# A change to a kernel

A Trainium2 kernel in raw Bass. Each change is traced through the code before it is run; then its result is given, and at the end why.

## The inputs

From the reference program:

~~~python
kernel_name = 'mk_seq_preln_d4_jaxref_r8_1ccb7e'
~~~

The reference program's inputs, by name, type and shape:

~~~text
L0_attn_x: float32 [8, 256, 128]
L0_attn_q_w: float32 [128, 128]
L0_attn_q_b: float32 [128]
L0_attn_k_w: float32 [128, 128]
L0_attn_k_b: float32 [128]
L0_attn_v_w: float32 [128, 128]
L0_attn_v_b: float32 [128]
L0_attn_o_w: float32 [128, 128]
L0_attn_o_b: float32 [128]
L0_ffn_w_gate: float32 [352, 128]
L0_ffn_w_up: float32 [352, 128]
L0_ffn_w_down: float32 [128, 352]
L1_attn_W_in: float32 [4, 512, 128]
L1_attn_conv_w: float32 [4, 256, 4]
L1_attn_conv_b: float32 [4, 256]
L1_attn_W_x: float32 [4, 40, 256]
L1_attn_W_dt: float32 [4, 256, 8]
L1_attn_b_dt: float32 [4, 256]
L1_attn_A_log: float32 [4, 256, 16]
L1_attn_Dp: float32 [4, 256]
L1_attn_W_out: float32 [4, 128, 256]
L1_attn_ln_w: float32 [4, 128]
L1_attn_ln_b: float32 [4, 128]
L1_ffn_w1_w: float32 [512, 128]
L1_ffn_w1_s: float32 [512]
L1_ffn_w2_w: float32 [512, 128]
L1_ffn_w2_s: float32 [512]
L1_ffn_h1_w: float32 [512, 512]
L1_ffn_h1_s: float32 [512]
L1_ffn_h2_w: float32 [512, 512]
L1_ffn_h2_s: float32 [512]
L1_ffn_w3_w: float32 [128, 512]
L1_ffn_w3_s: float32 [128]
L2_attn_w_attn: float32 [384, 128]
L2_attn_w_proj: float32 [128, 128]
L2_ffn_gate_w: float32 [8, 128]
L2_ffn_gate_b: float32 [8]
L2_ffn_w1: float32 [8, 512, 128]
L2_ffn_b1: float32 [8, 512]
L2_ffn_w2: float32 [8, 128, 512]
L2_ffn_b2: float32 [8, 128]
L3_attn_A_param: float32 [128]
L3_attn_B_vec: float32 [128]
L3_attn_C_vec: float32 [128]
L3_attn_D_vec: float32 [128]
L3_attn_W_proj: float32 [128, 128]
L3_attn_b_proj: float32 [128]
L3_attn_gamma: float32 [128]
L3_attn_beta: float32 [128]
L3_ffn_W_up: float32 [512, 128]
L3_ffn_W_down: float32 [128, 512]
L3_ffn_W_q: float32 [512, 128]
L3_ffn_keys: float32 [4, 64, 2, 64]
L3_ffn_down_embed: float32 [512, 128]
L3_ffn_up_embed: float32 [512, 128]
~~~

## The kernel

This version passes the check below. Parts that the changes do not touch are left out, as marked.

~~~python
from contextlib import ExitStack
import numpy as np
import concourse.bass as bass
from concourse import mybir
F32 = mybir.dt.float32
BF16 = mybir.dt.bfloat16
I32 = mybir.dt.int32
U32 = mybir.dt.uint32
ALU = mybir.AluOpType
ACT = mybir.ActivationFunctionType
AX = mybir.AxisListType
CH = 256
NB = 8
# ... lines 14 to 38 left out
    at, out = 0, {}
# ... lines 40 to 63 left out
def bc(a, *shape):
    return a.broadcast_to([128, *shape])
# ... lines 66 to 82 left out
        self.mem, self.size, self.at = mem, size, 0
# ... lines 84 to 102 left out
        before = self.place[-1] if self.place else {k: {"": 0} for k in self.sems}
# ... lines 104 to 110 left out
    def at(self, job, eng, name):
        return self.place[job][eng][name] if Line.listed else 1
# ... lines 113 to 130 left out
    def tick(self, name, on=None, by=1):
        at = self.here[on or self.eng]
        if not self.listed:
            assert name not in at, name
            at[name] = max(at.values()) + by
        assert name in at
        return by
# ... lines 138 to 142 left out
    dve = act = pool = sp = pe
ORDER = {
    "sp":
        "uf3s8f3s8f3s8f2sfs7f3s8f3s8f3s8f3s8f3sas2a2s5a4f2a2sb2afsabs6b3f3sbs7b4a6f3as3asas4fa2f2sas3as2abasab2sb3f3bs7b4s"
        "b3f2bs4bs4fs2f2sfs5f2s2fs6f2afs8ba3f3a2s5a3s3a3f2s3b3s2fs3b2fbf2sbs5b4a2s2fa5sf2as3as4a4b3abfa2bfs7bsbfb8sbsf3s6f"
        "a3s2as2fsa2fsa4sasasfs3f2s2b2s2b2ab2f3sbsbs4b3s2a3ba4f3s8a2f3as8a2b5af3as7b3sb3ab3f3sb2s8f2s2fs5a12b11aba13b3a2"
        "b13cabd",
    "pe":
        "a23u2abab13ab2abab6a2baba3bfbfbf2afasb3aba5ba3bafa2faf3sbab3a3b2sab2fab3abafb2sfsf3sbfb2fab2abfabf3bs2ba6sbfa6bf"
        "a2fbfafsfasa3ba4sab2fba4fsbsf2bfafsfa2sfbf2bf2bsb8sb2sfb6fasfbfbf2sb2fa3f3s2f2asfsbaba3baf2a3b2fbaf2bsa4b2asfabab"
        "a2fsfabfa2fbfbasa3ba3ba3sbafab2afbabfasa3fbafbasfab2a2ba3babsabfb3a2bfbafsbfbfsbabfababsabfba2sa3ba2bfa2b2afbabaf"
        "afa2fsb3ab4ab5sbfabababsafafsfafabfb4sb4fb2a2b3f2a4f2bfas2aba3b2absfa2b4a8faf2bfbfa2s2b2ababa3basa4b2a2fb3f2ab2fa"
        "fs2bab3fb5sb2a2bfabab3fab2fb2a2sbfabfsfba4sfba2ba3f2bf2sfasb4a4b3sabfa2bf2afafbafas2a2baba3babasabafb2afbafa2fbaf"
        "absfb2a2bababsa2ba2b2abab3a2bsbfa2ba2ba2bfa2fababfsfabfsbab2aba3ba2bsbab2fb2ab2fb3fbabf2abafa2b3asab5sa2b8sfa4ba"
        "f2bf2sfa4babsba2b2a2babsa2fa3baba3f2b4afafsa2faba2sa3b2a3bab2a2sabfa2b2afafb2sfafafa2bsab4sbfbasaba2fbasfa2fbfbf"
        "a2bsbafb3a2fbafbafafbsbfsb2a3bab3a2sbfba3bsbf2b4fafbfasb5abab3sab2fb4fbsfbfsf2a2b4ab3safb7f2a6bf2afbsa2sba4b2sab2"
        "fbabasa3b2a3b2ababsba6baba2sb2faba4ba2baba2b2aba3ba3bababa2b2a2ba2ba4baba2b2aba2b2abab3ab3ab3ababa2ba2ba4bababa3b"
        "aba2b4ab6ab8abcb12c3ba4bc2b2dab4d3cd2ba2cbd2c2b2ca2bad3",
    "dve":
        "a8u3ba3b7uaua2ua5b3a2fbfb2a7b5fb2fs3fs5b5sb2s3fs9fsfsfasasas7fa3fsf2s8asba4sfs4ababs3b2a2bfa2sa3fs2fs6bsbsb3fs8fs"
        "f2sbsbas8a2b2fbfababaf2sb2s10afs10fs2f2s9aba2f2baf2s2fbs14fa2bfb2fsfsafabsasab2sb2s6fb2s7a2f3bs3a3b2as2bs4fs10fs"
        "f2as3a2b2as6b3fbs2fs2f2s13fbf3bsbs3bs8asasasfasas2a2sfs2f2s11afa7fas3af2b2sa2s8a6ba2basfs2ba2sab2s4a2fb2f2ba7fb2s"
        "bs4b2s2bs2b2fsbs3bs2b7fbsas2abafbfbsafa2b2s4b7as5a2fa2fs2fsfa2s8abas3b2afsasb3fs5f2s6bsb4a2fs2b2s3ba3fafbfs2bsbs8"
        "fs6asfa2f2s3b2as3b4fs11f3s7b3s2bfs4a2s2fa2f2as2a2s8a2fa7sas2as2bafsbf2sfab2a8bs3basa2bfs3a2s4asababab6f2bsfs4bfs2"
        "b2a2s4bsb3a3b2asb3fsb3s3b2s2fsfsfabs2abas3b2as2fs8f2sfs7b2s4bfbfbfbfs12fs7fsf2bsb2s2bs5fs7fs2f2s10afasa2sfas2f2s"
        "a2bs3bs5ba4ba4bafb2a3s4a6fa2b3asfsbab2ab2sasbs2a2sbs2bsabs2a3b5sb3s3b4a2f2b2a4b4a4b10a7cb5c3b2da3c3a2cb2cb4acb3d6"
        "a3dcd2b3c2a3d3cabd",
    "act":
        "a17bua3u3ab6ab6ab2a2b5a2babafafafb2fbf2afbab2a2safabas2abs2fabafa2sf4sbsb2absa3s2bsab2sb2afbfbs3f2af2bs2bfbabsbf"
        "s2bafaf3bs2a2sasa2bas2a3bsas2af2a2bfbf2afs2a4s2a2sbasb2a2fsfbas3fbfbf2asasfsfsbaf2bfs2fsb2s2b4s3b2sb5fs3bf2abf3bs"
        "fsa2f2s4f2s2f2basabasafababfafs3a2fb3fa2f2s3a2bsba2bsa2sa2fa2fsbabfbafsfs2afababsasasab2asas2ab2f2ab2sasafbafbab2"
        "fafb2asa2bsb2absbsbsfbafs2fbfs2bfabfb2asasabafbasfs2absbfafbafsfabasb2asbabs2basabasafsfsfafbasf2b2absbsa2b2a2sfs"
        "fs2abafafbfasfba2sa2basb2sabsbsa3bfb2a4fsa3fsasfbfb2f2b2asbasa2bsa3basab2sas2b2abfbf2b2fbafas2bfb2abfb4sbsba3sb2f"
        "abfbs2absbsbfa2fbafsfa2ba2s3baba2s2f2s2fbfa2f2b3sa2sa2ba2bsbsbabfafabsfafsfasfas2ab2a2sabab2sasbabfbfasfbafafb2a"
        "b3sabfab2sasbasbsb2abs2bas2abfabsafs2afbfabfbfbaba2sbs2abasbabfbfasbafbafsafbafaba2bsbabasbsb2a3sabfasbsf2asbf2a2"
        "fbafa2sbabs2baba2ba2babs2a2sa2b2fba2sa2bf2bs3bfa2bfa2faba3fasab2a2b2ababsasbsasab2fbafs2fabfabf2as2b2sb2sbasbs2ab"
        "fbasfs2afbfbafbfb2ab3sbfasfbs2fabfsfasbfbs2ababsbsasbs2bf2absbf2bafbfsb2sbsbsbas2bsbfbfs2fafbf2sba2bsbasbsbabf2s"
        "a2sasabafbafsfabfabasa2babasababsab2abasa2babs4a3b4a3bsba3ba3ba2b4a6b2a3ba2b3a3baba2b3a3b3a3bab3ab3abab2ab4ab3a2b"
        "a2b2a3bab2abab2ab2ab2acb3cab4cb2ca2babc2b2dadb4d2cb2d2c2a2b2d3c2ba2cba2d3",
    "pool":
        "ua3b2u9ab2af2a2f2b2sfs2bs2fs5fs2as4f2s5fs2absa2s2fs3fs5fsbs5af2b2s5fs6fs5f3s2bs6faf2s5fbs3afsas4fs5fsasbs2fs2bsf"
        "s7fbfs5asfasasas2fs6fa9fsbas5ba5fa4babs3asafafb2s2b7sbfs4b7sb2abf2sbsb2s4f2as6bfs4fs3afsbs2fsas4fs4afsb2s2fs6fs3b"
        "sfs2a2fa2s6fa9s2asbfsfba5ba4sabsfsas3b6fsb2fbsbs2as2b4abfb5s2bsfs2as2fs5fs3bs3f2bs5fs4fsbs3fs5fs5afsa2sfas2bs2bs"
        "a4ba5bafs2a9b3ab4ab2sbs4b4s3b6aba2b3a4cb4dc4b4a3bcd4bca3d2",
}
def program(nc, ap):
    with ExitStack() as ctx:
        def sb(name, shape, dt=F32):
            return ctx.enter_context(nc.sbuf_tensor(name, shape, dt))
        def sem(name):
            return ctx.enter_context(nc.semaphore(name))
        Line.listed = False
        RING, MRING = 3, 5
        NG, NA = 6, 3
        MS, MP, MO_ = 4 * CH * (4 + NA + NG + 4), 2848, 4560
        X = sb("X", [128, 2 * NB, 128])
        xin = ap["x"].rearrange("(i p) f -> p i f", p=128)
        xout = ap["out"].rearrange("(i p) f -> p i f", p=128)
        SPECS = {"const": (CONST, NCONST), "l0a": (L0A, NL0A), "mb": (MB, 4 * NMB), "l1f": (L1F, NL1F), "l2a": (L2A, NL2A),
                 "mo": (MO, NMO), "l3a": (L3A, NL3A), "l3f": (L3F, NL3F)}
        W = {name: sb("w_" + name, [128, n]) for name, (spec, n) in SPECS.items()}
        loaded = {name: sem("d_" + name) for name in [*SPECS, "l0f", "cwr"]}
        x_in = [sem(f"d_x{i}") for i in range(4)]
        out_done = sem("d_out")
        def w(pack, name, base=0):
            at, n, shape = SPECS[pack][0][name]
            return shaped(W[pack][:, base + at:base + at + n], shape)
        def m(name, l):
            return w("mb", name, l * NMB)
        ident, hj, iota, bd = (w("const", k) for k in ("ident", "hj", "iota", "bd"))
        red, row_ = (w("const", k) for k in ("red", "row"))
        mem = sb("m", [128, MS + 2 * MP])
        wq4 = mem[:, 0:NL0F]
        cwr = shaped(mem[:, 4096:4096 + 4 * NL * CH], (NL, 4, CH))
        wc = sb("wc", [128, NL, 4, CH])
        spread = nc.dram_tensor("spread", (2, 32, CH), F32, kind="Internal").ap()
        mhalf = sb("mhalf", [128, 6])
        onesF = sb("onesF", [128, 128])
        wgT, wuT, wdT = sb("wgT", [128, 352]), sb("wuT", [128, 352]), sb("wdT", [128, 3, 128])
        Aneg, Apow, Wrev = sb("Aneg", [128, 4, 32]), sb("Apow", [128, 256]), sb("Wrev", [128, 256])
# ... lines 223 to 228 stand in the diff
            return Line(name, {k: sem(f"{name}_{k}") for k in ("pe", "dve", "act", "pool", *queues)})
        U = line("setup")
        S = line("scan", *[f"r{w}{q}" for w in range(2) for q in range(4)])
        F = line("front", "xw", "B0", "B1", "C0", "C1")
        S.y, F.bank = ps[0], ps[1]
        Os = [line(f"o{i}", *[f"w{k}" for k in range(MRING)]) for i in range(2)]
        for i, T in enumerate(Os):
            T.banks = ps[2 + 2 * i:4 + 2 * i]
            T.mem, T.vz = sb(f"o{i}", [128, MO_]), sb(f"o{i}_vz", [128, 2, 4, 128])
        def X2(c):
            return X[:, 2 * c:2 * c + 2, :]
        def ps2(b):
            return b[:, 0:CH].rearrange("p (a b) -> p a b", a=2)
        def halves_of(b):
            return b[:, :].rearrange("p (a b) -> p a b", a=2)
        def row(a):
            return bc(a.unsqueeze(1), 2, 128)
        def cut(i):
            return slice(i * 128, i * 128 + 128)
        Ps = [line(f"o{2 + i}") for i in range(2)]
        for i, T in enumerate(Ps):
            T.mem = mem[:, i * MO_:(i + 1) * MO_]
        Ps[0].banks = ps[0:2]
        Ps[1].banks = [flat(dtuB[:, 2 * i:2 * i + 2, :]) for i in range(2)]
        before, after, ready = [None] * NB, [None] * NB, [None] * NB
        held = [""]
        SETS = {"exp": "natural_log_exp_and_others", "silu": "silu_and_others", "gelu": "gelu_and_others",
                "sigmoid": "sigmoid_and_others"}
        def table(e, kind):
            if Line.listed and held[0] != kind:
                held[0] = kind
                e.preload_act_table_set(SETS[kind])
        def norm_views(v, V, blocks=2):
            v.st, v.mv, v.ve, v.rs, v.nb = V.get(blocks, 6), V.get(blocks, 2), V.get(blocks), V.get(blocks), V.get(blocks)
            v.blocks = blocks
        def norm_dve(e, n, T, v, src, p=""):
            for i in range(v.blocks):
                e.bn_stats(v.st[:, i, :], src[:, i, :]).then_inc(T.dve, n.tick(f"{p}st{i}"))
            for i in range(v.blocks):
                e.wait_ge(T.dve, n.dve(f"{p}st{i}"))
                e.bn_aggr(v.mv[:, i, :], v.st[:, i, :]).then_inc(T.dve, n.tick(f"{p}mv{i}"))
            yield
        def norm_pool(e, n, T, v, p=""):
            b = v.blocks
            e.wait_ge(T.dve, n.dve(f"{p}mv{b - 1}"))
            e.tensor_tensor(v.ve, v.mv[:, :, 1], mhalf[:, 2:2 + b], ALU.add).then_inc(T.pool, n.tick(f"{p}ve"))
            e.tensor_tensor(v.nb, v.mv[:, :, 0], mhalf[:, 4:4 + b], ALU.mult).then_inc(T.pool, n.tick(f"{p}ng"))
            e.wait_ge(T.pool, n.pool(f"{p}ve"))
            e.tensor_tensor(v.rs, v.ve, mhalf[:, 0:b], ALU.pow).then_inc(T.pool, n.tick(f"{p}rs"))
            e.wait_ge(T.pool, n.pool(f"{p}rs"))
            e.tensor_tensor(v.nb, v.nb, v.rs, ALU.mult).then_inc(T.pool, n.tick(f"{p}nb"))
        def norm_act(e, n, T, v, src, dst, p=""):
            e.wait_ge(T.pool, n.pool(f"{p}nb"))
            for i in range(v.blocks):
                e.activation(dst[:, i, :], src[:, i, :], ACT.Identity, bias=v.nb[:, i:i + 1],
                             scale=v.rs[:, i:i + 1]).then_inc(T.act, n.tick(f"{p}xn{i}"))
        def turn_pe(e, n, T, b, xn, p=""):
            for i in range(2):
                e.wait_ge(T.act, n.act(f"{p}xn{i}"))
                op = e.transpose(b[:, cut(i)], xn[:, i, :], ident)
            op.then_inc(T.pe, n.tick(f"{p}xT"))
        def turn_act(e, n, T, b, dst, scale=1.0, bias=0.0):
            e.wait_ge(T.pe, n.pe("xT"))
            e.activation(dst, b[:, 0:CH], ACT.Identity, bias=bias, scale=scale).then_inc(T.act, n.tick("xT"))
        def quant_dve(e, n, T, x, nb, q, p):
            am, sc, inv, tmp = q
            x3 = x.rearrange("p (b k) -> p b k", k=16)
            e.tensor_reduce(am, x3, AX.X, ALU.max, apply_absolute_value=True).then_inc(T.dve, n.tick(f"{p}am"))
            e.wait_ge(T.dve, n.dve(f"{p}am"))
            e.tensor_scalar(sc, am, 1.0 / 6.0, 1e-12, ALU.mult, ALU.max).then_inc(T.dve, n.tick(f"{p}sc"))
            e.wait_ge(T.dve, n.dve(f"{p}sc"))
            e.reciprocal(inv, sc).then_inc(T.dve, n.tick(f"{p}i0"))
            e.wait_ge(T.dve, n.dve(f"{p}i0"))
            e.tensor_scalar(inv, inv, 1.0 - 2.0 ** -22, None, ALU.mult).then_inc(T.dve, n.tick(f"{p}i1"))
            e.wait_ge(T.dve, n.dve(f"{p}i1"))
            e.tensor_tensor(x3, x3, bc(inv.unsqueeze(2), nb, 16), ALU.mult).then_inc(T.dve, n.tick(f"{p}xn"))
            yield
            e.wait_ge(T.dve, n.dve(f"{p}xn"))
            e.tensor_single_scalar(tmp.bitcast(I32), x.bitcast(I32), 0x7F800000, ALU.bitwise_and).then_inc(T.dve, n.tick(f"{p}ex"))
            e.wait_ge(T.dve, n.dve(f"{p}ex"))
            e.tensor_scalar(tmp, tmp, 1.0, 1.5 * 2.0 ** 22, ALU.max, ALU.mult).then_inc(T.dve, n.tick(f"{p}st"))
            e.wait_ge(T.dve, n.dve(f"{p}st"))
            e.tensor_tensor(x, x, tmp, ALU.add).then_inc(T.dve, n.tick(f"{p}up"))
            yield
            e.wait_ge(T.dve, n.dve(f"{p}up"))
            e.tensor_tensor(x, x, tmp, ALU.subtract).then_inc(T.dve, n.tick(f"{p}dn"))
            e.wait_ge(T.dve, n.dve(f"{p}dn"))
            e.tensor_tensor(x3, x3, bc(sc.unsqueeze(2), nb, 16), ALU.mult).then_inc(T.dve, n.tick(f"{p}q"))
            yield
        def spikes_dve(e, n, T, cur, acc, out, p):
            e.tensor_scalar(acc, cur, STEPS[0], None, ALU.is_gt).then_inc(T.dve, n.tick(f"{p}0"))
            for k in range(1, 4):
                e.wait_ge(T.dve, n.dve(f"{p}{k - 1}"))
                e.scalar_tensor_tensor(acc if k < 3 else out, cur, STEPS[k], acc, ALU.is_gt, ALU.add).then_inc(
                    T.dve, n.tick(f"{p}{k}"))
                yield
        def spread_pool(e, n, T, v):
            v4 = v.rearrange("p i (g j e) -> p i g j e", g=4, j=4)
            for j in range(4):
                e.tensor_copy(T.vz[:, :, j, :].rearrange("p i (g x) -> p i g x", g=4)[:, :, :, 8 * (j % 2):8 * (j % 2) + 8],
                              v4[:, :, :, j, :]).then_inc(T.pool, n.tick(f"vz{j}"))
        def divide_act(e, n, T, b, v, what):
            e.wait_ge(T.pe, n.pe(what))
            e.copy(v.zs, b[:, :]).then_inc(T.act, n.tick("zs"))
            yield
            e.wait_ge(T.pe, n.pe("yt"))
            e.copy(v.yT, b[:, 0:CH]).then_inc(T.act, n.tick("yT"))
            yield
        def divide_pe(e, n, T, b, other, v):
            e.wait_ge(T.act, n.act("zs"))
            for t in range(2):
                for k in range(2):
                    op = e.transpose(other[:, cut(2 * t + k)], v.zs[:, (2 * k + t) * 128:(2 * k + t) * 128 + 128], ident)
            op.then_inc(T.pe, n.tick("zt"))
            yield
            e.wait_ge(T.dve, n.dve("y"))
            for t in range(2):
                op = e.transpose(b[:, cut(t)], v.yn[:, cut(t)], ident)
            op.then_inc(T.pe, n.tick("yt"))
            yield
            e.wait_ge(T.act, n.act("yT"))
        def divide_dve(e, n, T, other, v, number, op):
            all_ = other[:, :].rearrange("p (k s j e) -> p k s j e", s=2, j=2, e=8)
            e.wait_ge(T.pe, n.pe("zt"))
            e.tensor_scalar(v.dn, all_[:, :, 1, :, 0], number, None, op).then_inc(T.dve, n.tick("dn"))
            e.wait_ge(T.dve, n.dve("dn"))
            e.reciprocal(v.dr, v.dn).then_inc(T.dve, n.tick("dr"))
            e.wait_ge(T.dve, n.dve("dr"))
            e.tensor_tensor(v.yn.rearrange("p (k j e) -> p k j e", j=2, e=8), all_[:, :, 0, :, :],
                            bc(v.dr.unsqueeze(3), 16, 2, 8), ALU.mult).then_inc(T.dve, n.tick("y"))
            yield
        def enter_dve(e, n, T, c, late):
            if n.dve():
                e.wait_ge(T.dve, n.dve())
            if late:
                front, job = after[c]
                e.wait_ge(front.dve, front.done(job))
        class Setup(Stage):
            def sp(self, e, n):
                e.dma_start(W["const"][:, :], ap["const"]).then_inc(loaded["const"], 16)
                e.dma_start(X[:, 0:4, :], xin[:, 0:4, :]).then_inc(x_in[0], 16)
                e.dma_start(W["l0a"][:, :], ap["l0a"]).then_inc(loaded["l0a"], 16)
                e.dma_start(wq4, ap["l0f"]).then_inc(loaded["l0f"], 16)
                for i in range(1, 4):
                    e.dma_start(X[:, 4 * i:4 * i + 4, :], xin[:, 4 * i:4 * i + 4, :]).then_inc(x_in[i], 16)
                e.dma_start(W["mb"][:, :], ap["mb"]).then_inc(loaded["mb"], 16)
                e.dma_start(mem[:, 4096:4096 + 4 * NL * CH], ap["cwr"]).then_inc(loaded["cwr"], 16)
                for name in ("l1f", "l2a", "mo", "l3a", "l3f"):
                    e.dma_start(W[name][:, :], ap[name]).then_inc(loaded[name], 16)
                yield
            def pool(self, e, n):
# ... lines 380 to 385 stand in the diff
                    for j in range(4):
                        at = 16 + 8 * (j % 2)
                        op = e.memset(T.vz[:, :, j, :].rearrange("p i (g x) -> p i g x", g=4)[:, :, :, at:at + 8], 1.0)
                    op.then_inc(U.pool, n.tick(T.name))
                e.memset(onesF[:, :], 1.0).then_inc(U.pool, n.tick("onesF"))
                for i, v in enumerate(chains):
                    e.memset(v.xT[:, 0:3], 0.0).then_inc(U.pool, n.tick(f"xT{i}"))
                yield
                e.wait_ge(loaded["mb"], 16)
                e.wait_ge(loaded["cwr"], 16)
                for l in range(NL):
                    e.tensor_tensor(wc[:, l, :, :], cwr[:, l, :, :], bc(m("win", l)[:, 0:CH].unsqueeze(1), 4, CH),
                                    ALU.mult).then_inc(U.pool, n.tick(f"wc{l}"))
                    yield
                e.wait_ge(loaded["const"], 16)
                for l in range(NL):
                    e.wait_ge(U.pool, n.pool(f"wc{l}"))
                    e.tensor_tensor(m("win", l)[:, 0:CH].rearrange("p (h c) -> p h c", h=2), bc(ident.unsqueeze(1), 2, 128),
                                    bc(m("dp", l).unsqueeze(2), 2, 128), ALU.mult).then_inc(U.pool, n.tick(f"dp{l}"))
                    yield
                for i in range(NA):
                    op = e.memset(dA[i][:, :, 0:1], 0.0)
                op.then_inc(U.pool, n.tick("dA"))
                yield
            def dve(self, e, n):
                T = Os[1]
                V = Views(T.mem, MO_)
                q = [V.get(70), V.get(70), V.get(70), V.get(1120)]
                e.wait_ge(loaded["l0f"], 16)
                yield from quant_dve(e, n, U, wq4, 70, q, "w")
                e.wait_ge(U.act, n.act("A"))
                e.tensor_scalar(Aneg[:, :, :], Aneg[:, :, :], -1.0, None, ALU.mult).then_inc(U.dve, n.tick("A"))
                yield
                e.wait_ge(loaded["const"], 16)
                e.tensor_copy(identb[:, :], ident)
                e.tensor_scalar(later[:, :], iota, row_, 1.0, ALU.is_ge, ALU.subtract).then_inc(U.dve, n.tick("order"))
                e.wait_ge(U.dve, n.dve("order"))
                e.tensor_scalar(later[:, :], later[:, :], 3.3895313892515355e38, None, ALU.mult).then_inc(U.dve, n.tick("after"))
                e.tensor_scalar(notx[:, :, :], bc(ident[:, 0:8].unsqueeze(2), 8, 128), 1.0, 3.3895313892515355e38,
                                ALU.subtract, ALU.mult).then_inc(U.dve, n.tick("notx"))
                yield
                e.wait_ge(U.act, n.act("sg"))
                for k in range(7):
                    e.tensor_tensor(asg[:, k + 1:k + 2], asg[:, k:k + 1], asg[:, k:k + 1], ALU.mult).then_inc(
                        U.dve, n.tick(f"sq{k}"))
                    e.wait_ge(U.dve, n.dve(f"sq{k}"))
                e.memset(Apow[:, 0:1], 1.0).then_inc(U.dve, n.tick("p"))
                e.tensor_tensor(Wrev[:, 255:256], w("l3a", "b"), w("l3a", "c"), ALU.mult).then_inc(U.dve, n.tick("r"))
                for k in range(8):
                    h = 1 << k
                    e.wait_ge(U.dve, n.dve(f"r{k - 1}" if k else "r"))
                    e.tensor_scalar(Apow[:, h:2 * h], Apow[:, 0:h], asg[:, k:k + 1], None, ALU.mult).then_inc(
                        U.dve, n.tick(f"p{k}"))
                    e.tensor_scalar(Wrev[:, 256 - 2 * h:256 - h], Wrev[:, 256 - h:256], asg[:, k:k + 1], None,
                                    ALU.mult).then_inc(U.dve, n.tick(f"r{k}"))
                yield
            def pe(self, e, n):
                banks = Os[1].banks
                e.wait_ge(loaded["const"], 16)
                e.wait_ge(U.dve, n.dve("wq"))
                for k, at in enumerate((0, 384)):
                    for i in range(3):
                        r = 128 if i < 2 else 96
                        op = e.transpose(banks[k][:, i * 128:i * 128 + r], wq4[0:r, at + i * 128:at + i * 128 + 128], ident[0:r, 0:r])
                    op.then_inc(U.pe, n.tick(f"w{k}"))
                yield
                e.wait_ge(U.act, n.act("w0"))
                for i in range(3):
                    r = 128 if i < 2 else 96
                    op = e.transpose(banks[0][0:r, cut(i)], wq4[:, 768 + i * 128:768 + i * 128 + r], ident)
                op.then_inc(U.pe, n.tick("w2"))
                yield
            def act(self, e, n):
                table(e, "exp")
                e.wait_ge(loaded["mb"], 16)
                for l in range(NL):
                    at = l * NMB + MB["alog"][0]
                    op = e.activation(Aneg[:, l, :], W["mb"][:, at:at + 32], ACT.Exp)
                op.then_inc(U.act, n.tick("A"))
                yield
# ... lines 466 to 478 left out
        class L0Attn(Stage):
# ... lines 480 to 504 left out
                e.wait_ge(loaded["l0a"], 16)
                e.wait_ge(T.pe, n.pe("v"))
                e.tensor_tensor(v.xn, ps2(T.banks[0]), row(w("l0a", "vb")), ALU.add).then_inc(T.dve, n.tick("v"))
                e.wait_ge(T.dve, n.dve("v"))
                yield from spikes_dve(e, n, T, v.xn, v.va, v.va, "u")
                e.wait_ge(T.dve, n.dve("c3"))
                for j in range(4):
                    e.tensor_scalar(v.km[j], v.qk[:, 1, :], hj[:, j:j + 1], None, ALU.mult).then_inc(T.dve, n.tick(f"m{j}"))
                yield
                yield from divide_dve(e, n, T, T.banks[0], v, 4.0, ALU.mult)
                e.wait_ge(T.pool, n.pool("ob"))
                e.wait_ge(T.pe, n.pe("o"))
                e.tensor_tensor(X2(c), ps2(T.banks[0]), X2(c), ALU.add).then_inc(T.dve, n.tick("x"))
                yield
            def pool(self, e, n, c):
                v, T = self, self.T
                if not n.dve():
                    e.wait_ge(U.pool, U.at(0, "pool", "mhalf"))
                norm_pool(e, n, T, v)
                yield
                e.wait_ge(T.act, n.act("xn1"))
                e.wait_ge(loaded["l0a"], 16)
                e.tensor_tensor(X2(c), X2(c), row(w("l0a", "ob")), ALU.add).then_inc(T.pool, n.tick("ob"))
                yield
                e.wait_ge(T.dve, n.dve("u3"))
                e.wait_ge(U.pool, U.at(0, "pool", T.name))
                spread_pool(e, n, T, v.va)
                yield
            def act(self, e, n, c):
                v, T = self, self.T
                norm_act(e, n, T, v, X2(c), v.xn)
                yield
                turn_act(e, n, T, T.banks[0], v.xT)
                yield
                e.wait_ge(T.pe, n.pe("qk"))
                e.wait_ge(loaded["l0a"], 16)
                for i, name in enumerate(("q", "k")):
                    e.activation(v.cur[:, i, :], T.banks[1][:, i * CH:i * CH + CH], ACT.Identity,
                                 bias=w("l0a", name + "b")).then_inc(T.act, n.tick(name))
                yield
                score = self.score_banks(c)
                for h in range(16):
                    table(e, "exp")
                    e.wait_ge(T.pe, n.pe(f"s{h}"))
                    if h >= 4:
                        e.wait_ge(T.pe, n.pe(f"z{h // 4 - 1}{h % 4}"))
                    e.activation(v.Pr[h % 4], score[h % len(score)], ACT.Exp, scale=SC).then_inc(T.act, n.tick(f"e{h}"))
                    yield
                yield from divide_act(e, n, T, T.banks[1], v, "z33")
            def pe(self, e, n, c):
                v, T = self, self.T
                a, z = T.banks
                if not n.dve():
                    e.wait_ge(loaded["const"], 16)
                    if T is Os[1]:
                        e.wait_ge(U.act, U.at(0, "act", "w3"))
                turn_pe(e, n, T, a, v.xn)
                yield
                e.wait_ge(T.act, n.act("xT"))
                e.wait_ge(loaded["l0a"], 16)
                for i, name in enumerate(("q", "k")):
                    op = e.matmul(z[:, i * CH:i * CH + CH], w("l0a", name), v.xT, start=True, stop=True)
                op.then_inc(T.pe, n.tick("qk"))
                for i in range(2):
                    op = e.matmul(a[:, cut(i)], v.xT[:, cut(i)], w("l0a", "v"), start=True, stop=True)
                op.then_inc(T.pe, n.tick("v"))
                yield
                e.wait_ge(T.dve, n.dve("v"))
                score = self.score_banks(c)
                def values(j):
                    e.wait_ge(T.act, n.act(f"e{4 * j + 3}"))
                    e.wait_ge(T.pool, n.pool("vz3"))
                    for kt in range(2):
                        for g in range(4):
                            op = e.matmul(z[32 * g:32 * g + 32, j // 2 * CH:j // 2 * CH + CH], T.vz[:, kt, j, 32 * g:32 * g + 32],
                                          v.Pr[g][:, kt * CH:kt * CH + CH], start=j == 0 and kt == 0, stop=j % 2 == 1 and kt == 1,
                                          skip_group_check=True)
                            if kt == 1:
                                op.then_inc(T.pe, n.tick(f"z{j}{g}"))
                for h in range(16):
# ... lines 585 to 590 stand in the diff
                        op = e.matmul(score[h % len(score)][:, kt * CH:kt * CH + CH], v.km[j][32 * g:32 * g + 32, cut(kt)],
                                      v.qk[32 * g:32 * g + 32, 0, :], start=True, stop=True)
                    op.then_inc(T.pe, n.tick(f"s{h}"))
                    yield
                    if h % 4 == 0 and h:
                        values(h // 4 - 1)
                        yield
                values(3)
                yield
                yield from divide_pe(e, n, T, z, a, v)
                for i in range(2):
                    op = e.matmul(a[:, cut(i)], v.yT[:, cut(i)], w("l0a", "o"), start=True, stop=True)
                op.then_inc(T.pe, n.tick("o"))
                yield
        class L0Ffn(Stage):
            def __init__(self, T):
                v, V = self, Views(T.mem, MO_)
                v.T = T
                v.xn, tmp, v.xT, v.h, htmp = V.get(2, 128), V.get(CH), V.get(CH), V.get(2, 352), V.get(704)
                norm_views(v, V)
                v.q = [V.get(16), V.get(16), V.get(16), tmp]
                v.g = [V.get(352) for _ in range(2)]
                v.hq = [V.get(44), V.get(44), V.get(44), htmp]
                v.hT = V.get(3, CH)
            def dve(self, e, n, c):
                v, T = self, self.T
                enter_dve(e, n, T, c, False)
                yield from norm_dve(e, n, T, v, X2(c))
                e.wait_ge(T.act, n.act("xn1"))
                yield from quant_dve(e, n, T, flat(v.xn), 16, v.q, "a")
                for i in range(2):
                    e.wait_ge(T.act, n.act(f"g{i}"))
                    e.wait_ge(T.pe, n.pe(f"u{i}"))
                    e.tensor_tensor(v.h[:, i, :], T.banks[0][:, 0:352], v.g[i], ALU.mult).then_inc(T.dve, n.tick(f"h{i}"))
                    yield
                e.wait_ge(T.dve, n.dve("h1"))
                yield from quant_dve(e, n, T, flat(v.h), 44, v.hq, "h")
                e.wait_ge(T.pe, n.pe("d"))
                e.tensor_tensor(X2(c), ps2(T.banks[0]), X2(c), ALU.add).then_inc(T.dve, n.tick("x"))
                yield
            def pool(self, e, n, c):
                norm_pool(e, n, self.T, self)
                yield
            def act(self, e, n, c):
                v, T = self, self.T
                norm_act(e, n, T, v, X2(c), v.xn)
                yield
                turn_act(e, n, T, T.banks[0], v.xT)
                yield
                for i in range(2):
                    table(e, "silu")
                    e.wait_ge(T.pe, n.pe(f"g{i}"))
                    e.activation(v.g[i], T.banks[1][:, 0:352], ACT.Silu).then_inc(T.act, n.tick(f"g{i}"))
                    yield
                for k in range(3):
                    r = 128 if k < 2 else 96
                    e.wait_ge(T.pe, n.pe(f"t{k}"))
                    e.copy(v.hT[0:r, k, :], T.banks[(k + 1) % 2][0:r, 0:CH]).then_inc(T.act, n.tick(f"t{k}"))
                    yield
            def pe(self, e, n, c):
                v, T = self, self.T
                a, b = T.banks
                e.wait_ge(T.dve, n.dve("aq"))
                turn_pe(e, n, T, a, v.xn)
                yield
                e.wait_ge(T.act, n.act("xT"))
                e.wait_ge(U.act, U.at(0, "act", "w3"))
                for i in range(2):
                    if i:
                        e.wait_ge(T.act, n.act("g0"))
                    e.matmul(b[:, 0:352], v.xT[:, cut(i)], wgT[:, :], start=True, stop=True).then_inc(T.pe, n.tick(f"g{i}"))
                    if i:
                        e.wait_ge(T.dve, n.dve("h0"))
                    e.matmul(a[:, 0:352], v.xT[:, cut(i)], wuT[:, :], start=True, stop=True).then_inc(T.pe, n.tick(f"u{i}"))
                    yield
                e.wait_ge(T.dve, n.dve("hq"))
                for k in range(3):
                    r = 128 if k < 2 else 96
                    if k == 2:
                        e.wait_ge(T.act, n.act("t0"))
# ... lines 671 to 696 left out
        class Front(Stage):
# ... lines 698 to 724 left out
            def sp(self, e, n, k):
# ... lines 726 to 735 left out
                for i, what in enumerate("BC"):
# ... lines 737 to 739 left out
                    e.dma_start(BC[k % 2][:, 4 * CH * i:4 * CH * (i + 1)], of.unsqueeze(0).broadcast_to([32, 4, 4 * CH])).then_inc(
# ... lines 741 to 845 left out
        class Scan(Stage):
            def sp(self, e, n, k):
# ... lines 848 to 850 left out
                for q in range(4):
                    for w in range(2):
# ... lines 853 to 858 left out
                        e.dma_start(R[q][:, half], v.dt2[32 * q:32 * q + 32, half].unsqueeze(1).broadcast_to([32, 4, 2 * CH])).then_inc(
# ... lines 860 to 882 left out
            def dve(self, e, n, k):
                for g in range(8):
# ... lines 885 to 895 left out
                    e.tensor_tensor(dtuB[:, :, :], bc(R[q][:, (2 + h) * CH:(3 + h) * CH].unsqueeze(1), 4, CH), Br[k % 2], ALU.mult).then_inc(
# ... lines 897 to 914 left out
            def pe(self, e, n, k):
# ... lines 916 to 920 left out
                for h in range(2):
                    e.matmul(S.y[:, h * CH:h * CH + CH], m("win", l)[:, h * 128:h * 128 + 128], chains[k % 2].u[:, h, :],
                             start=h == 0, stop=False, skip_group_check=True)
                yield
                for h in range(2):
                    for j in range(4):
                        for q in range(4):
# ... lines 928 to 930 left out
                            op = e.matmul(S.y[32 * q:32 * q + 32, h * CH:h * CH + CH], red, G[(8 * k + g) % NG][:, j, :],
                                          start=False, stop=j == 3, skip_group_check=True)
# ... lines 933 to 935 left out
        class L1Ffn(Stage):
# ... lines 937 to 996 left out
            def pe(self, e, n, c):
# ... lines 998 to 1027 left out
                for k in range(4):
                    if k in (0, 3):
                        e.wait_ge(T.act, n.act(f"h2{max(k, 2)}"))
                    for i in range(2):
                        op = e.matmul(T.banks[1][:, cut(i)], v.ha[:, k, cut(i)], v.ring[10 % RING][:, cut(k)],
                                      start=k == 0 and i == 0, stop=k == 3, skip_group_check=True)
                op.then_inc(T.pe, n.tick("d"))
                yield
        class L2Attn(Stage):
# ... lines 1037 to 1104 left out
            def pe(self, e, n, c):
# ... lines 1106 to 1129 left out
                for k in range(2):
                    e.matmul(nd[:, k * CH + 128:k * CH + CH], v.SZ[:, k, :, :, :].rearrange("p a b c -> p (a b c)"), v.qT[:, 128:256],
                             start=k == 0, stop=False, skip_group_check=True)
                yield
                def scores(p):
# ... lines 1135 to 1138 left out
                    e.wait_ge(U.dve, U.at(0, "dve", "after"))
                    e.matmul(b[:, :].rearrange("p (a b) -> p a b", a=4), identb[:, :], bc(later[:, :].unsqueeze(1), 4, 128),
                             start=True, stop=False, skip_group_check=True)
                    g = slice(32 * (p % 4), 32 * (p % 4) + 32)
                    for i in range(2):
                        e.wait_ge(T.act, n.act(f"k{2 * (p // 4) + i}"))
                        for t in range(2):
                            op = e.matmul(b[:, i * CH + t * 128:i * CH + t * 128 + 128], v.km[2 * (p // 4) + i][g, cut(t)], v.qT[g, cut(t)],
                                          start=False, stop=True, skip_group_check=True)
                    op.then_inc(T.pe, n.tick(f"s{p}"))
                def values(j):
                    e.wait_ge(T.act, n.act(f"p{2 * j + 1}"))
                    e.wait_ge(T.pool, n.pool("vz3"))
                    for i in range(2):
                        for t in range(2):
                            for p in (2 * j, 2 * j + 1):
                                g, k = p % 4, p // 4
                                op = e.matmul(nd[32 * g:32 * g + 32, k * CH + t * 128:k * CH + t * 128 + 128],
                                              T.vz[:, t, 2 * k + i, 32 * g:32 * g + 32], v.Pr[p % 3][:, i, t, :],
                                              start=False, stop=i == 1, skip_group_check=True)
# ... lines 1159 to 1178 left out
        class L2Ffn(Stage):
# ... lines 1180 to 1203 left out
            def dve(self, e, n, c):
# ... lines 1205 to 1210 left out
                e.tensor_tensor(v.lg, T.banks[1][:, 0:16].rearrange("p (a b) -> p a b", a=2), bc(w("mo", "gb").unsqueeze(1), 2, 8),
# ... lines 1212 to 1222 left out
                e.tensor_tensor(v.mk, bc(iota.unsqueeze(1), 2, 128), bc(v.ixf, 2, 128), ALU.is_equal).then_inc(T.dve, n.tick("mk"))
# ... lines 1224 to 1248 left out
            def pe(self, e, n, c):
# ... lines 1250 to 1259 left out
                def hidden(p):
                    e.wait_ge(*self.landed(n, p // 2 * 2))
                    for j in range(2):
                        e.matmul(b[:, j * CH:j * CH + CH], v.ring[p // 2 * 2 % MRING][:, cut(p % 2 * 2 + j)], v.xT,
                                 start=j == 0, stop=False, skip_group_check=True)
                def others_off(p):
                    e.matmul(halves_of(b), notx[:, p // 2, :], bc(v.mb.unsqueeze(1), 2, CH),
                             start=False, stop=True, skip_group_check=True).then_inc(T.pe, n.tick(f"h{p}"))
                def down(p):
                    if p % 2 == 0:
                        e.wait_ge(*self.landed(n, p + 1))
                    for j in range(2):
                        for i in range(2):
                            op = e.matmul(a[:, cut(i)], v.hd[p % 2][:, j, cut(i)], v.ring[(p // 2 * 2 + 1) % MRING][:, cut(p % 2 * 2 + j)],
                                          start=False, stop=p == 15 and j == 1, skip_group_check=True)
# ... lines 1275 to 1287 left out
                for i in range(2):
                    e.matmul(a[:, cut(i)], v.mT[0:8, cut(i)], w("mo", "b2")[0:8, :], start=i == 0, stop=False, skip_group_check=True)
# ... lines 1290 to 1300 left out
        class L3Attn(Stage):
# ... lines 1302 to 1307 left out
            def dve(self, e, n, c):
# ... lines 1309 to 1317 left out
                e.tensor_tensor_scan(v.sc, bc(onesF[:, 0:1], CH), v.xa, 0.0, ALU.mult, ALU.add).then_inc(T.dve, n.tick("s0"))
# ... lines 1319 to 1367 left out
        class L3Ffn(Stage):
# ... lines 1369 to 1385 left out
            def dve(self, e, n, c):
# ... lines 1387 to 1390 left out
                for i in range(2):
# ... lines 1392 to 1400 left out
                    e.tensor_tensor(v.t8e, v.t8, bc(v.t8[:, :, 0:1], 8, 8), ALU.subtract).then_inc(T.dve, n.tick(f"te{i}"))
                    e.wait_ge(T.dve, n.dve(f"i{i}3"))
                    e.tensor_scalar(v.fl, v.ixu, 8.0, None, ALU.is_ge).then_inc(T.dve, n.tick(f"fl{i}"))
                    e.tensor_tensor(v.s3, v.s3, bc(v.t8[:, :, 0:1], 8, 64), ALU.subtract).then_inc(T.dve, n.tick(f"ss{i}"))
# ... lines 1405 to 1411 left out
                    e.tensor_tensor(a4, bc(v.t8e[:, 0:4, :].unsqueeze(3), 4, 8, 8), bc(v.t8e[:, 4:8, :].unsqueeze(2), 4, 8, 8),
# ... lines 1413 to 1418 left out
                    e.tensor_tensor(v.msk, v.al, bc(v.s8[:, :, 7:8], 4, 64), ALU.is_ge).then_inc(T.dve, n.tick(f"mk{i}"))
# ... lines 1420 to 1446 left out
            def pool(self, e, n, c):
# ... lines 1448 to 1450 left out
                for i in range(2):
# ... lines 1452 to 1455 left out
                    for p in range(2):
                        if p:
                            e.wait_ge(T.dve, n.dve(f"ri{i}"))
                            e.tensor_tensor(v.e64, v.e64, bc(v.rinv.unsqueeze(2), 4, 64), ALU.mult).then_inc(T.pool, n.tick(f"r{i}"))
# ... lines 1460 to 1462 left out
                            e.tensor_tensor(p4, p4, bc(flat(v.fl).unsqueeze(2), 32, 8), ALU.mult).then_inc(T.pool, n.tick(f"p{i}"))
                            yield
                        for h in (2 * p, 2 * p + 1):
# ... lines 1466 to 1468 left out
                            e.tensor_tensor(Eh, bc(v.s3[:, h, 0:8].unsqueeze(2), 8, 64), bc(v.s3[:, 4 + h, :].unsqueeze(1), 8, 64),
# ... lines 1470 to 1522 left out
            def pe(self, e, n, c):
# ... lines 1524 to 1535 left out
                for i in range(2):
# ... lines 1537 to 1562 left out
                    for h in range(4):
# ... lines 1564 to 1568 left out
                        for k in range(4):
                            op = e.matmul(a[:, cut(k)], v.Em[h % 2][:, cut(k)], ident, is_transpose=True, start=h == 0 and k == 0, stop=h == 3,
                                          skip_group_check=True)
# ... lines 1572 to 1583 left out
        class L3Half(Stage):
# ... lines 1585 to 1600 left out
            def dve(self, e, n, c, i):
# ... lines 1602 to 1606 left out
                else:
                    e.wait_ge(F.dve, F.done(after[NB - 1][1]))
# ... lines 1609 to 1620 left out
                e.tensor_tensor(v.t8e, v.t8, bc(v.t8[:, :, 0:1], 8, 8), ALU.subtract).then_inc(T.dve, n.tick("te"))
                e.wait_ge(T.dve, n.dve("i3"))
                e.tensor_scalar(v.fl, v.ixu, 8.0, None, ALU.is_ge).then_inc(T.dve, n.tick("fl"))
                e.tensor_tensor(v.s3, v.s3, bc(v.t8[:, :, 0:1], 8, 64), ALU.subtract).then_inc(T.dve, n.tick("ss"))
# ... lines 1625 to 1630 left out
                e.tensor_tensor(a4, bc(v.t8e[:, 0:4, :].unsqueeze(3), 4, 8, 8), bc(v.t8e[:, 4:8, :].unsqueeze(2), 4, 8, 8),
# ... lines 1632 to 1637 left out
                e.tensor_tensor(v.msk, v.al, bc(v.s8[:, :, 7:8], 4, 64), ALU.is_ge).then_inc(T.dve, n.tick("mk"))
# ... lines 1639 to 1663 left out
            def pool(self, e, n, c, i):
# ... lines 1665 to 1671 left out
                for p in range(2):
                    if p:
                        e.wait_ge(T.dve, n.dve("ri"))
                        e.tensor_tensor(v.e64, v.e64, bc(v.rinv.unsqueeze(2), 4, 64), ALU.mult).then_inc(T.pool, n.tick("r"))
# ... lines 1676 to 1678 left out
                        e.tensor_tensor(p4, p4, bc(flat(v.fl).unsqueeze(2), 32, 8), ALU.mult).then_inc(T.pool, n.tick("p"))
                        yield
                    for h in (2 * p, 2 * p + 1):
# ... lines 1682 to 1684 left out
                        e.tensor_tensor(Eh, bc(v.s3[:, h, 0:8].unsqueeze(2), 8, 64), bc(v.s3[:, 4 + h, :].unsqueeze(1), 8, 64),
# ... lines 1686 to 1727 left out
            def pe(self, e, n, c, i):
# ... lines 1729 to 1756 left out
                for h in range(4):
# ... lines 1758 to 1762 left out
                    for k in range(4):
                        op = e.matmul(a[:, cut(k)], v.Em[h % 2][:, cut(k)], ident, is_transpose=True, start=h == 0 and k == 0, stop=h == 3,
                                      skip_group_check=True)
# ... lines 1766 to 1788 left out
        for c in range(NB):
            after[c] = (F, next(k for k, (b, l) in enumerate(UNITS) if b == c and l == NL - 1) + 2)
# ... lines 1791 to 1832 left out
        at, m, _ = spec[name]
# ... lines 1834 to 1845 left out
def layout(i):
# ... lines 1847 to 1858 left out
    for l in range(4):
        wx = g("L1_attn_W_x")[l].T
        bc = [8 + 16 * w + 4 * j + i for i in range(4) for w in range(2) for j in range(4)]
        xs = wx[:, bc + list(range(8))]
# ... lines 1863 to 1912 left out
~~~

## The check

Each version is built for the chip and then run in the instruction-level simulator with its race detector on. The run must end, and the outputs must be finite and agree with the reference within bounds. A version can fail by a data race, a semaphore race, a deadlock, NaN or inf, wrong values, a read of memory that it has not written, or a refusal by the build. The simulator fills memory that was never written with NaN and refuses most reads of bytes that still belong to an earlier tile. The race detector takes semaphore waits and drains, with what follows from them, as order. Queue order serves between TensorE's matmuls and transposes, except in the row-tile case below; on another engine it does not order a compute instruction's write after an earlier compute instruction's read, whatever the distance. It also counts as data races, when nothing orders them, two engines on one PSUM bank and 32-partition quadrant, reads included; two matmuls from different row tiles of one tiling mode into one bank and quadrant; and two Pool instructions in which different Q7 cores both read or both write the same 16 partitions, the cores being counted from each operand's start partition. A wait on an engine's compute instruction covers its earlier compute instructions. Most reads of SBUF or PSUM bytes last written under another tensor's name are refused, padding included.

## Change 1, to the kernel above

~~~diff
--- before.py
+++ after.py
@@ -223,6 +223,7 @@
         asg = sb("asg", [128, 12])
         identb, later = sb("identb", [128, 128], BF16), sb("later", [128, 128], BF16)
         notx = sb("notx", [128, 8, 128], BF16)
+        zerob = sb("zerob", [128, 128], BF16)
         ps = [ctx.enter_context(nc.psum_tensor(f"ps{i}", [128, 512], F32)) for i in range(6)]
         dtuB = ctx.enter_context(nc.psum_tensor("dtuB", [128, 4, CH], F32))
         def line(name, *queues):
@@ -380,6 +381,7 @@
                 for at, value in ((0, -0.5), (2, EPS), (4, -1.0)):
                     op = e.memset(mhalf[:, at:at + 2], value)
                 op.then_inc(U.pool, n.tick("mhalf"))
+                e.memset(zerob[:, :], 0.0).then_inc(U.pool, n.tick("zerob"))
                 for T in Os:
                     e.memset(T.vz[:, :, :, :], 0.0).then_inc(U.pool, n.tick(T.name + "0"))
                     e.wait_ge(U.pool, n.pool(T.name + "0"))
@@ -585,6 +587,12 @@
                     j, g = divmod(h, 4)
                     if g == 0:
                         e.wait_ge(T.dve, n.dve(f"m{j}"))
+                    if h == 5:
+                        e.wait_ge(U.pool, U.at(0, "pool", "zerob"))
+                        e.wait_ge(U.dve, U.at(0, "dve", "after"))
+                    if h > 4:
+                        e.matmul(z[:, :].rearrange("p (a b) -> p a b", a=4), zerob[:, :], bc(identb[:, :].unsqueeze(1), 4, 128),
+                                 start=False, stop=False, skip_group_check=True)
                     if h >= len(score):
                         e.wait_ge(T.act, n.act(f"e{h - len(score)}"))
                     for kt in range(2):
~~~

### Trace

1. Hunks in order.
 - Hunk 1: new SBUF tensor `zerob`, [128, 128] BF16, 256 bytes per partition.
 - Hunk 2: Pool in `Setup` memsets `zerob` and increments `U.pool` under the new tick "zerob".
 - Hunk 3: PE in `L0Attn`. At h == 5 it waits on `U.pool` "zerob" and `U.dve` "after". For h = 5..15 it issues a matmul of `zerob` with `identb` broadcast to 4×128 into all of `z` (= `T.banks[1]`, one 2 KiB bank), with start=False.

2. `zerob`: is it written before its read, and does it fit? The memset is in Pool's first `u` step, and the PE wait names its tick. The memset needs nothing from PE. The growth is 256 bytes; the total cannot be formed because the widths of several allocations are left out. The ticks are computed by `n.tick` and looked up by name, so the extra increment shifts later `U.pool` values consistently. Closed by `U.at(0, "pool", "zerob")`.

3. Operands: both are BF16, K = 128, M = 128, N = 4*128 = 512 fp32 columns, which is one bank, the limit the Trainium skill's PSUM page gives for one matmul output. The pattern keeps partitions in dim 0. Legal.

4. Do the zeros spoil the sums in `z`? For h = 4 the scores are issued, then `values(0)`; the first zero matmul follows at h = 5. `values(0)` uses start at kt == 0 in each of four quadrants, clearing the bank's bits and writing columns 0..255. Per the skill's PSUM page, a matmul without the first flag adds where the bit is set and overwrites where clear. So columns 0..255 gain 0, and columns 256..511 become 0 with bits set. `values(2)` at h = 12 then adds to 0 instead of overwriting. The last zero matmul, h = 15, precedes `values(3)`. Values stay right provided `identb` is finite.

5. Does another engine touch `z` meanwhile? ACT reads q and k from `T.banks[1]`; `values(0)` already waited for "e3", later on ACT. The next ACT read waits for "z33", after every zero matmul. The zero matmuls and `values` both use all 128 rows, so no distinct row tiles meet in `z`. Closed by `divide_act(e, n, T, T.banks[1], v, "z33")`.

6. `identb`: `e.tensor_copy(identb[:, :], ident)` has no increment, but "after" is a later DVE instruction, and the wait covers earlier ones. Data order is sound. The remaining question: can DVE reach "after" while PE stands at h = 5 of the first job?

7. The queue orders come from `ORDER`. Does one letter mean one generator step? Setup on Pool has 1 + 4 + 4 + 1 = 10 yields, with NL = 4 layers, and the Pool string gives `ua3b2u9`, ten. Setup on PE has 2 yields, and its string has `u2`. Setup on DVE has 3 (quant) + 1 + 1 + 1 = 6, and its string begins `a8u3ba3b7uaua2u`, six. The reading fits.

8. DVE: the fifth `u` holds `identb` and "after". Before it come 8 + 3 + 1 = 12 steps of `a`. Printed DVE steps of `L0Attn` are `spikes_dve` "u" (3), the m step (1), `divide_dve` (1) and x (1). The start of this method is left out; with one norm step and three for the "c" spikes, `a8` ends exactly after the m step. Step 9 is then `divide_dve`, inside `a3`, ahead of "after". Unless the left-out lines held many more yields, the division precedes it.

9. PE: `a23u2`. Step 1 is the transpose, 2 is qk/v, then 19 steps for sixteen heads and three `values`, 22 for `values(3)`, 23 for "zt". This confirms that `a` is a first-job `L0Attn` and that "zt" comes well after h = 5, which is step 9.

10. Cycle: PE at h == 5 waits for `U.dve` "after". DVE must first pass `e.wait_ge(T.pe, n.pe("zt"))` in `divide_dve`. "zt" is issued by PE only after head 15. Both queues are in order, so neither advances. The old L2Attn wait for "after" comes much later on PE and does not meet this. The zerob wait has no such loop, since its memset is in Pool's first step.

11. Weighing: the arithmetic, bits, operands and bank accesses close. The circular wait is fixed by program order and holds on every schedule, in the first `L0Attn` job, before any output. The forecast is a deadlock; the left-out beginning of the DVE method is the residual doubt.

Verdict before the run: it deadlocks (chance of passing: 5 in 100).

### Result

The version deadlocked.

~~~text
DeadlockException: Deadlock detected!
simulate(): machine quiescent with 32 timeline(s) still parked — deadlock:
  core 0 I-14044: parked on SemWait { wait: SyncWait { sync_type: semaphore, id: 140, ant_name: Some("o0_pe"), wait_mode: sem_ge_imm, wait_value: Some(13), wait_reg: None }, receive_overhead_ns: 4 }
  core 0 I-1601: parked on SemWait { wait: SyncWait { sync_type: semaphore, id: 116, ant_name: Some("setup_dve"), wait_mode: sem_ge_imm, wait_value: Some(13), wait_reg: None }, receive_overhead_ns: 29 }
  core 0 I-18547: parked on SemWait { wait: SyncWait { sync_type: semaphore, id: 151, ant_name: Some("o1_act"), wait_mode: sem_ge_imm, wait_value: Some(2), wait_reg: None }, receive_overhead_ns: 8 }
  core 0 I-67: parked on SemWait { wait: SyncWait { sync_type: semaphore, id: 133, ant_name: Some("front_act"), wait_mode: sem_ge_imm, wait_value: Some(9), wait_reg: None }, receive_overhead_ns: 0 }
  core 0 I-9260: parked on SemWait { wait: SyncWait { sync_
~~~

## Trying a fix

Step 10 found it. I-1601 awaits `setup_dve` 13: ten quant ticks "w", then "A", "order", "after". I-14044 awaits `o0_pe` 13, which is "s5", after xT, qk, v, five scores, four z. The message is cut. A repair needs finite BF16 data from outside that DVE step; `zerob` already serves.

~~~diff
--- before.py
+++ after.py
@@ -590,7 +590,6 @@
                     if h == 5:
                         e.wait_ge(U.pool, U.at(0, "pool", "zerob"))
-                        e.wait_ge(U.dve, U.at(0, "dve", "after"))
                     if h > 4:
-                        e.matmul(z[:, :].rearrange("p (a b) -> p a b", a=4), zerob[:, :], bc(identb[:, :].unsqueeze(1), 4, 128),
+                        e.matmul(z[:, :].rearrange("p (a b) -> p a b", a=4), zerob[:, :], bc(zerob[:, :].unsqueeze(1), 4, 128),
                                  start=False, stop=False, skip_group_check=True)
                     if h >= len(score):
~~~

The extra matmuls keep their count, shape and bank, and both operands now come from the Pool memset that the remaining wait covers. That memset needs nothing from PE, so the loop is gone. Products are zero, so `z` keeps its sums. No tick or allocation changes. The main risk is a race or space fault that the deadlock hid, or a bank shared through the left-out `score_banks`; both look unlikely. Chance of passing: 90 in 100.

The patched version passed the check.

The pass confirms that the added DVE wait was the blocking one and that `zerob` alone can feed the matmuls; the patched version was not run on a chip. It does not show where DVE stood. The patch cures the fault, adds no order, and keeps all eleven zero matmuls per job. It gives up `identb` as moving operand. "A repair needs" is too narrow: moving the `Setup` steps up to "after" forward in both the DVE and the ACT strings could also serve (not run).

## Why change 1 failed

The deciding rule rests on step 7's reading, since the code that reads `ORDER` is left out: each engine works through its string in order, so a wait must not need something placed behind what it blocks. Before the change, in the printed lines, "after" was awaited only in `scores` of `L2Attn`, late on PE. A chip would hang too: the Trainium skill's page on debugging hangs lists unsatisfiable semaphore waits as a cause (not run).

The trace in hindsight. The forecast was right, and steps 8 to 10 decided it. The recounts hold: ten, two and six `Setup` steps on Pool, PE and DVE; twelve `a` steps before the fifth `u`; h == 5 at PE step 9 and "zt" at 23. Step 8 rested on the left-out start of the `L0Attn` DVE method, assuming one norm step and three for the "c" spikes; no run shows that start. The trace missed a second loop that does not need those lines. The DVE step before "after" waits for `U.act` "A". The ACT string has `a17` before its first `u`, where "A" is issued. The printed `L0Attn` ACT method makes those 17 steps one norm, one turn, one q/k and the exponentials of heads 0 to 13. The exponential of head 5 needs "s5", which PE issues only after the new wait. The patched version's pass in the simulator also supports step 4: adding zeros to `z` leaves the outputs within bounds.

To carry over. When a new cross-engine wait is added inside an early job, find where the other engine's fixed order places the awaited tick. Check that nothing before that tick waits on work queued behind the new wait.
